# A change to a kernel

A Trainium2 kernel in Tile for eight cores. Each change is traced through the code before it is run; then its result is given, and at the end why.

## The inputs

From the reference program:

~~~python
kernel_name = 'mk_adaln_d1_jaxref_r8_e1b811'
~~~

The reference program's inputs, by name, type and shape, before any split over the cores:

~~~text
L0_attn_embeddings: bfloat16 [16, 256, 128]
L0_attn_guidance_trajectories: bfloat16 [64, 128]
L0_ffn_wqkv: bfloat16 [2, 128, 1536]
L0_ffn_q_scale: bfloat16 [2, 64]
L0_ffn_k_scale: bfloat16 [2, 64]
L0_ffn_wo: bfloat16 [2, 512, 128]
L0_ffn_ln_g: bfloat16 [2, 128]
L0_ffn_ln_b: bfloat16 [2, 128]
L0_ffn_w1: bfloat16 [2, 128, 682]
L0_ffn_b1: bfloat16 [2, 682]
L0_ffn_w2: bfloat16 [2, 341, 128]
L0_ffn_b2: bfloat16 [2, 128]
L0_c: bfloat16 [16, 128]
L0_wmod: bfloat16 [128, 768]
~~~

## The kernel

This version passes the check below. Parts that the changes do not touch are left out, as marked.

~~~python
import numpy as np
import ml_dtypes
import concourse.bass as bass
import concourse.tile as tile
from concourse import mybir
FP = mybir.dt.float32
BF = mybir.dt.bfloat16
HF = mybir.dt.float16
ACT = mybir.ActivationFunctionType
ALU = mybir.AluOpType
AX = mybir.AxisListType
B = 2
S = 256
D = 128
H = 8
HID = 341
CH = [(0, 114), (114, 114), (228, 113)]
# ... lines 18 to 24 left out
def _consts():
    cols = {}
    parts = []
    off = 0
    def add(name, a):
# ... lines 30 to 33 left out
        cols[name] = (off, a.shape[1])
# ... lines 35 to 53 left out
    e0 = off
# ... lines 55 to 77 left out
    sc = base[:, None] ** ((t[None, :] - 128) / 32.0)
    c, s_ = np.cos(fr), np.sin(fr)
    for nm, f in (("tq", np.sqrt(8.0) * sc), ("tk", np.sqrt(8.0) / sc)):
        add(nm, np.tile(np.concatenate([-s_ * f, c * f, s_ * f], 1), (4, 1)))
    add("cen", np.eye(128) - 1.0 / 128)
    add("avg", np.full((128, 128), 1.0 / 128))
    return np.concatenate(parts, 1).astype(np.float16), masks, cols, early, e0
class PB:
    def __init__(self, name, dt=FP):
        self.name, self.dt, self.t, self.left = name, dt, None, 0
# ... lines 88 to 93 stand in the diff
    def __init__(self):
        self.ops = []
        self.need = []
        self.aset = []
        self.cont = []
        self.tag = []
        self.cur = None
        self.avail = {}
# ... lines 102 to 107 stand in the diff
        self.aset.append(aset)
        self.cont.append(cont)
        self.tag.append(self.cur)
    def prepare(self):
        ops = self.ops
        n = len(ops)
        self.preds = preds = [set() for _ in range(n)]
# ... lines 115 to 119 left out
        for i, (eng, cost, fn, r, w) in enumerate(ops):
# ... lines 121 to 125 left out
            for k in w:
# ... lines 127 to 130 left out
                rd = readers.pop(k, [])
# ... lines 132 to 143 left out
    def solve(self, nbank=8, bias=None, choice=None, gamma=0.0, margin=0.0, hold=0.01):
# ... lines 145 to 147 left out
        ops, succ, banks, need, aset = self.ops, self.succ, self.banks, self.need, self.aset
# ... lines 149 to 176 left out
        while len(out) < n:
# ... lines 178 to 181 left out
            for e, lst in ready.items():
                ef = efree[e]
                bs, bi, cands = 1e9, -1, []
# ... lines 185 to 220 left out
            eng = engs[i]
# ... lines 222 to 245 left out
def P_(cols):
    return cols / 1200.0
def V_(cols, rate=1.04, ptr=0):
    return 0.065 + cols * rate / 1000.0 + 0.06 * ptr
def A_(cols, psum=True, ptr=0):
    return (0.05 if psum else 0.093) + cols * 0.000833 + 0.093 * ptr
def kernel(tc: tile.TileContext, ins: dict, outs: list) -> None:
    nc = tc.nc
    pe, dve, act, pool = nc.tensor, nc.vector, nc.scalar, nc.gpsimd
    blob, masks, cols, early, e0 = _consts()
    table = nc.inline_tensor(blob, name="const_blob")
# ... lines 257 to 263 left out
    ):
        def SB(name, shape, dt):
            return wp.tile(list(shape), dt, name=name)
        x = SB("x", [128, 2, 2, D], BF)
        cst = SB("cst", [128, ncol], HF)
        cT = SB("cT", [128, 2], BF)
        wmod = SB("wmod", [128, 6, D], BF)
        G = SB("G", [64, D], BF)
        identb = SB("identb", [128, 128], BF)
# ... lines 273 to 287 stand in the diff
            for hh in range(4):
# ... lines 289 to 294 stand in the diff
            nc.sync.dma_start(
                out=a[:], in_=ins["L0_ffn_wqkv"][l, :, :].rearrange("k (a h r e) -> k a h r e", a=3, h=H, r=2)
            )
            wqkv.append(a)
            if l == 0:
                nc.sync.dma_start(out=cst[:, early:], in_=table[:, early:])
                nc.sync.dma_start(out=identb[:], in_=idb[:, :])
                nc.sync.dma_start(out=msk[:], in_=mtable[:, :])
            wqk.append(SB("wqk%d" % l, [128, 2, 2, 2, 4, 32], BF))
            a = SB("wo%d" % l, [128, 4, D], BF)
            nc.sync.dma_start(out=a[:], in_=ins["L0_ffn_wo"][l, :, :].rearrange("(c p) d -> p c d", p=128))
            wo.append(a)
            a = SB("w1%d" % l, [128, 2 * HID], BF)
            nc.sync.dma_start(out=a[:], in_=ins["L0_ffn_w1"][l, :, :])
            w1.append(a)
            a = SB("w2%d" % l, [114, 3, D], BF)
            nc.sync.dma_start(
                out=a[:, 0:2, :], in_=ins["L0_ffn_w2"][l, 0:228, :].rearrange("(c p) d -> p c d", p=114)
            )
            nc.sync.dma_start(out=a[:113, 2, :], in_=ins["L0_ffn_w2"][l, 228:341, :])
            w2.append(a)
            if l == 0:
                b1v = ins["L0_ffn_b1"][:, :].rearrange("l (h f) -> f (l h)", h=2)
                for c, (c0, cn) in enumerate(CH):
                    nc.sync.dma_start(out=b1b[:cn, :, :, c].rearrange("p l h -> p (l h)"), in_=b1v[c0 : c0 + cn, :])
        ident = C("ident")
        def const(name, v, dt=FP, shape=(128, 1)):
            t = SB(name, shape, dt)
            dve.memset(t[:], v)
            return t
        onescol = const("onescol", 1.0, BF)
        ones = const("ones", 1.0, HF, (128, 128))
        eps = const("eps", 1e-5)
# ... lines 328 to 337 stand in the diff
            for i in range(3):
                dve.memset(vaug[b][i][:, :, 64:65], 1.0)
        G4 = SB("G4", [64, D + 1], HF)
        pool.memset(G4[:, D : D + 1], 0.0)
        O = Plan()
        O.avail = {
            "x": 2.4, "c": 2.8, "wmod": 4.0, "cst0": 4.3, "G": 4.5, "cst1": 4.8, "cols": 8.5, "b1": 16.0, "wqkv0": 6.0, "cst2": 8.2,
            "identb": 8.4, "msk": 8.9, "wo0": 9.6, "w10": 10.0, "w20": 10.6, "wqkv1": 12.0, "wo1": 12.5, "w11": 13.0, "w21": 13.5,
        }
        cpool = [0]
        def T(nm, shape=(128, 2), dt=FP):
            cpool[0] += 1
            return SB("%s_%d" % (nm, cpool[0]), shape, dt)
        def cp(eng, out, in_):
            if eng == "ACT":
                act.copy(out, in_)
            elif eng == "DVE":
                dve.tensor_copy(out, in_)
            else:
                pool.tensor_copy(out, in_)
        def scale(eng, out, in_, s_):
            if eng == "ACT":
                act.mul(out, in_, s_)
            else:
                (dve if eng == "DVE" else pool).tensor_scalar(out, in_, s_, None, ALU.mult)
        def AD(cols):
            return {"ACT": A_(cols), "DVE": V_(cols)}
        def mm(out, l_, r_, start=True, stop=True, **kw):
            pe.matmul(out, l_, r_, start=start, stop=stop, **kw)
        O.cur = "m"
        th, den, om = T("th"), T("den"), T("om")
        scs = [T("sc", dt=BF) for _ in range(3)]
        O("ACT", A_(2, False), lambda: act.activation(th[:], cT[:], ACT.Exp, scale=-1.0), ["c"], ["th"])
# ... lines 371 to 394 stand in the diff
        O("DVE", V_(2), lambda: dve.tensor_scalar(ca06[:], mod1[:, 1, :], 0.6, None, ALU.mult), ["mod1"], ["ca06"])
        cg = T("cg", (128, 2, 2, D), HF)
        dgb = T("dgb", (128, 2, D), HF)
        for b in range(2):
            p_m = PB("p_m")
            for i in range(2):
                dg = T("dg", (128, 128), HF)
                src = ca06[:, b : b + 1] if i == 0 else cgT[:, 0, b : b + 1]
                O(
                    "DVE", V_(128, 0.26, 1), lambda dg=dg, src=src: dve.tensor_scalar(dg[:], ident, src, None, ALU.mult),
# ... lines 405 to 415 left out
        O.cur = "g"
# ... lines 417 to 419 left out
        O("DVE", V_(1), lambda: dve.tensor_scalar(gss[:], gss[:], 1e-16, None, ALU.max), ["gss"], ["gss2"])
        O("ACT", A_(1, False), lambda: act.activation(gl[:], gss[:], ACT.Ln), ["gss2"], ["gl"])
        O("ACT", A_(1, False), lambda: act.activation(grs[:], gl[:], ACT.Exp, scale=-0.5), ["gl"], ["grs"])
        O("DVE", V_(128, 0.26, 1), lambda: dve.tensor_scalar(gn[:], G[:], grs[:], None, ALU.mult), ["grs"], ["gn"])
# ... lines 424 to 426 left out
        O("POOL", 0.5, lambda: pool.tensor_scalar(G4[:, :D], G[:], 0.4, None, ALU.mult), ["G"], ["G4"])
# ... lines 428 to 432 left out
                        "POOL", 0.34, lambda l=l, j=j, g=g: pool.tensor_copy(
                            wqk[l][:, j, g, :, :, :], wqkv[l][:, j, 4 * g : 4 * g + 4, :, :].rearrange("k h r e -> k r h e")
                        ), ["wqkv%d" % l], [("wqk", l, j)],
                    )
        O.cur = "w"
        colT = T("colT", (128, 14))
        O("DVE", {"DVE": V_(14), "ACT": A_(14, False), "POOL": 0.12}, lambda g_: cp(g_, colT[:], colb[:]), ["cols"], ["colT"])
        b1c = T("b1c", (114, 2, 2, 3))
        for l in range(2):
            p_v = PB("p_v")
            def f(l=l, p_v=p_v):
                for hf in range(2):
                    for c, (c0, cn) in enumerate(CH):
                        c1 = hf * HID + c0
                        mm(
                            p_v.t[:cn, hf * 3 + c : hf * 3 + c + 1], w1[l][:, c1 : c1 + cn], colb[:, 10 + l : 11 + l],
                            True, True, skip_group_check=True,
                        )
            O("PE", 0.6, f, ["cols", "w1%d" % l], [p_v])
            def f(l=l, p_v=p_v):
                pb = p_v.t[:, 0:6].rearrange("p (h c) -> p h c", h=2)
# ... lines 454 to 459 stand in the diff
                "POOL", 1.9, lambda l=l: pool.tensor_scalar(w1s[l][:], w1[l][:], colT[:, 8 + l : 9 + l], None, ALU.mult),
                ["colT", "w1%d" % l], ["w1s%d" % l],
            )
        tabs = [T("tab", (128, 2, 2, 512), HF) for l in range(2)]
        for l in range(2):
            for j, nm in ((1, "tk"), (0, "tq")):
                for hf in range(2):
                    src = C(nm)[:, 256:768] if hf == 0 else C(nm)[:, 0:512]
                    O(
                        "DVE", {"DVE": V_(512, 0.26, 1), "ACT": A_(512, False, 1), "POOL": 1.53},
                        lambda g_, l=l, j=j, hf=hf, src=src: scale(
# ... lines 471 to 488 left out
                    "DVE", bcols, lambda i=i: dve.tensor_scalar(
                        dst[:, b, i, :], src[:, b, i, :], mv[:, i, 0:1], rs[:, i : i + 1], ALU.subtract, ALU.mult
                    ), [(tg, "rs", b), (tg, "mv", b)], [(tg, "n", b, i)],
                )
        def front(b):
# ... lines 494 to 497 left out
            def f():
                for i in range(2):
                    mm(p_d.t[:, :256], xn[:, b, i, :], d[i], i == 0, i == 1)
# ... lines 501 to 504 left out
            O("DVE", V_(256, 1.04, 1), lambda: dve.tensor_scalar(difT[:], p_d.t[:, :256], m1, None, ALU.mult), [p_d, "mod1"], [("difT", b)])
            def f():
                for t in range(2):
                    ts = slice(t * 128, t * 128 + 128)
                    mm(p_dm.t[:, 128 + t : 129 + t], sqd[:, ts], onescol[:])
            O("PE", 0.06, f, [("sqd", b)], [p_dm])
            def f():
                for t in range(2):
                    ts = slice(t * 128, t * 128 + 128)
                    mm(p_dm.t[:, t * 64 : t * 64 + 64], difT[:, ts], gnT[:])
            O("PE", 0.11, f, [("difT", b), "gnT"], [p_dm])
            def f():
                for t in range(2):
                    for i in range(2):
                        mm(p_t.t[:, t * 128 : t * 128 + 128], d[i][:, t * 128 : t * 128 + 128], xn[:, b, i, :], i == 0, i == 1)
# ... lines 520 to 523 left out
            K = lambda *n: [(k, b) for k in n]
            O("DVE", V_(2), lambda: dve.tensor_scalar(msafe[:], mag2(), 1e-18, None, ALU.max), [p_dm], K("msafe"))
            O("DVE", V_(2), lambda: dve.tensor_scalar(val[:], mag2(), 1e-12, None, ALU.is_gt), [p_dm], K("val"))
# ... lines 527 to 531 left out
                "DVE", V_(128), lambda: dve.tensor_reduce(
                    dm[:], p_dm.t[:, :128].rearrange("p (k g) -> p k g", k=2), AX.X, ALU.max, negate=True
                ), [p_dm], K("dm"),
            )
            O("DVE", V_(2), lambda: dve.scalar_tensor_tensor(inv2[:], inv[:], 2.0, val[:], ALU.mult, ALU.mult), K("inv", "val"), K("inv2"))
            O("DVE", V_(2), lambda: dve.tensor_mul(nb[:], dm[:], inv2[:]), K("dm", "inv2"), K("nb"))
            for t in range(2):
                O(
                    "ACT", 0.385, lambda t=t: act.activation(
                        e[:, b, t, :], p_dm.t[:, t * 64 : t * 64 + 64], ACT.Exp, bias=nb[:, t : t + 1],
                        scale=inv2[:, t : t + 1], accum_out=esum[:, t : t + 1],
                    ), [p_dm] + K("nb", "inv2"), K("e"),
                )
            O("DVE", V_(2), lambda: dve.tensor_scalar(t1[:], ex[:], 1.0, None, ALU.add), K("ex"), K("t1"))
            O("DVE", V_(16), lambda: dve.reciprocal(t1[:], t1[:]), K("t1"), K("t2"))
            O("DVE", V_(2), lambda: dve.tensor_scalar(mw[:], t1[:], 2.0, -1.0, ALU.mult, ALU.add), K("t2"), K("mw"))
            O("DVE", V_(2), lambda: dve.scalar_tensor_tensor(alpha[:], mw[:], 0.5, inv2[:], ALU.mult, ALU.mult), K("mw", "inv2"), K("alpha"))
            O("POOL", 0.12, lambda: pool.tensor_copy(z[:, b, :, D : D + 1], mw[:, :, None]), K("mw"), K("z"))
            for t in range(2):
                O(
                    "DVE", V_(128, 1.04, 1), lambda t=t: dve.scalar_tensor_tensor(
                        z[:, b, t, :D], p_t.t[:, t * 128 : t * 128 + 128], alpha[:, t : t + 1], cg[:, b, 0, :], ALU.mult, ALU.mult
                    ), [p_t] + K("alpha", "cg"), K("z"),
# ... lines 555 to 558 left out
                    "DVE", 0.2, lambda t=t: dve.tensor_scalar(
                        eb[:, b, t, :], e[:, b, t, :], esum[:, t : t + 1], mw[:, t : t + 1], ALU.mult, ALU.mult
                    ), K("es", "mw"), K("eb"),
                )
            p_u, p_o = PB("p_u"), PB("p_o")
            w = [C("wp0"), C("wp1")]
            def f():
                for i in range(2):
                    mm(p_u.t[:64, 0:256], eb[:, b, i, :], w[i], i == 0, i == 1)
# ... lines 568 to 571 left out
            def f():
                for t in range(2):
                    for i in range(2):
                        mm(pv_()[:, t, :], w[i][:, t * 128 : t * 128 + 128], z[:, b, i, :], t == 0 and i == 0, False, skip_group_check=True)
            O("PE", P_(516), f, K("z") + ["cst1"], [p_o], need=2)
            def f():
                for t in range(2):
                    mm(pv_()[:, t, :], U[:, t * 128 : t * 128 + 128], G4[:], False, True, skip_group_check=True)
            O("PE", P_(258), f, K("U") + ["G4"], [p_o])
            ws, tr = T("ws"), T("tr", (128, 2, D))
            O("DVE", V_(2), lambda: dve.tensor_scalar(ws[:], pv_()[:, :, D], 1e-8, None, ALU.max), [p_o], K("ws"))
            O("DVE", V_(16), lambda: dve.reciprocal(ws[:], ws[:]), K("ws"), K("ws2"))
            for t in range(2):
                O(
                    "DVE", V_(128, 1.04, 1), lambda t=t: dve.scalar_tensor_tensor(
                        tr[:, t, :], pv_()[:, t, :D], ws[:, t : t + 1], cg[:, b, 1, :], ALU.mult, ALU.mult
                    ), [p_o] + K("ws2", "cg"), [("tr", b, t)],
                )
                O("DVE", V_(128), lambda t=t: dve.tensor_add(x1[:, b, t, :], tr[:, t, :], x[:, b, t, :]), [("tr", b, t)], [("x1", b, t)])
            layernorm(x1, hn, b, "y", lambda i: [("x1", b, i)], 0.28)
# ... lines 592 to 602 stand in the diff
                pp_ = ph(slice(64, 128))
                act.activation(
# ... lines 605 to 621 stand in the diff
        X_ = [[T("X", (128, 2, 512), HF) for j in range(2)] for b in range(2)]
        mAB = [[[T("mAB", (128, 2, 2, 256), HF) for h in range(2)] for j in range(2)] for b in range(2)]
        P__ = [T("P", (128, 4, 512), HF) for b in range(2)]
# ... lines 625 to 638 stand in the diff
                sq, lss, rb, X = sq_[b][j], lss_[b][j], rb_[b][j], X_[b][j]
                px = [PB("p_qk") for _ in range(2)]
                for hf in range(2):
                    def f(hf=hf, j=j, px=px):
                        for g in range(2):
                            mm(px[hf].t[:, g * 256 : g * 256 + 256], wqk[l][:, j, g, hf, :, :], xs)
                    O("PE", P_(512), f, [xk, ("wqk", l, j)], [px[hf]], need=3 - hf, cont=hf == 1)
                    O("ACT", A_(512), lambda hf=hf, sq=sq, px=px: act.activation(sq[:, hf, :], px[hf].t[:], ACT.Square), [px[hf]], [("sq", b, j, hf)])
                p_r = PB("p_r")
# ... lines 648 to 660 left out
                for hf in range(2):
                    O(
                        "DVE", V_(512), lambda hf=hf, X=X, rb=rb, px=px: dve.scalar_tensor_tensor(
                            X[:, hf, :], rb[:], 1e12, px[hf].t[:], ALU.min, ALU.mult
                        ), [px[hf], ("rb", b, j)], [("X", b, j, hf)],
                    )
                    def f(g_, hf=hf, X=X, j=j):
                        xin = X[:, hf, :].rearrange("p (g t) -> p g t", g=2)
                        tb = tabs[l][:, j, hf, :].rearrange("p (r t) -> p r t", r=2)
                        (dve if g_ == "DVE" else pool).tensor_tensor(
# ... lines 671 to 692 stand in the diff
                for ab in range(2):
                    for par in range(2):
                        for hh in range(4):
                            hs = slice(32 * hh, 32 * hh + 32)
                            if par == 0:
                                rhs = mr[hs, ab, None, :, :].broadcast_to([32, 2, 2, 128])
                            else:
                                rhs = mr[hs, ab, 1, None, :].broadcast_to([32, 4, 128])
                            mm(
                                pss[hh].t[64 * par : 64 * par + 64, :], idr[hs, ab, :], rhs, ab == 0, False,
# ... lines 703 to 721 stand in the diff
                        mt_in[b][:, 32 * hh : 32 * hh + 4], pss[hh].t.rearrange("p (k n) -> p k n", k=4), AX.X, ALU.max, negate=True
                    ), [pss[hh]], [("mt", b)],
                )
            p_mt = PB("p_mt", BF)
            O("PE", P_(128), lambda: pe.transpose(p_mt.t[:, :128], mt_in[b][:], identb[:]), [("mt", b), "identb"], [p_mt, ("pmt", b)], cont=True)
            O("DVE", V_(128, 0.52), lambda: dve.tensor_copy(mT[:], p_mt.t[:, :128]), [p_mt], [("mT", b)])
            O.cur = (b, l + 1, "st")
            pst = [PB("p_st%d" % hh) for hh in range(4)]
            def f():
                for ab in range(2):
                    for typ in (1, 0):
                        for hh in range(4):
                            hs = slice(32 * hh, 32 * hh + 32)
                            ov = pst[hh].t.rearrange("p (g w q) -> p g w q", g=2, w=4)
                            w0, nw = (1, 3) if typ else (0, 1)
                            mm(
                                ov[:, :, w0 : w0 + nw, :], mr[hs, ab, typ, :],
# ... lines 739 to 755 stand in the diff
                        for hh in range(4):
                            hs = slice(32 * hh, 32 * hh + 32)
                            mm(
                                pst[hh].t[:, g * 256 + p_ * 128 : g * 256 + p_ * 128 + 128],
                                C("selm%d" % (2 * g + p_))[hs, :], mT[hs, :],
                                False, True, tile_position=(32 * hh, 0), skip_group_check=True,
                            )
            O("PE", P_(512) + 0.11, f, [("mT", b)], pst)
            for hh in range(4):
# ... lines 765 to 767 left out
            for p_ in range(2):
                for g in range(2):
                    p_o = PB("p_o2")
                    def f(p_=p_, g=g, p_o=p_o):
                        for hh in range(4):
                            for par in range(2):
                                ki = 0 if p_ == 0 else 1 + par
                                q0 = g * 256 + 128 * p_ + 64 * par
                                mm(
                                    p_o.t[64 * par : 64 * par + 64, hh * 65 : hh * 65 + 65],
                                    P[:, hh, q0 : q0 + 64], vaug[b][ki][:, 4 * g + hh, :], tile_position=(0, 64 * par),
                                )
                    O("PE", 0.3, f, [("P", b)] + vk, [p_o])
# ... lines 781 to 791 stand in the diff
                for g in range(2):
                    def f(p_=p_, p_t=p_t, g=g):
                        for c in range(2 * g, 2 * g + 2):
                            pe.transpose(p_t.t[:, c * 128 : c * 128 + 128], on[:, p_, 2 * c : 2 * c + 2, :], ident)
                    O("PE", P_(256), f, [("on", b, p_, g)], [p_t])
                O(
                    "ACT", AD(512), lambda g_, p_=p_, p_t=p_t: cp(
                        g_, oT[:, :, 128 * p_ : 128 * p_ + 128], p_t.t[:, :512].rearrange("p (c t) -> p c t", c=4)
# ... lines 800 to 823 stand in the diff
            O("PE", P_(256), lambda: mm(p_c.t[:, :256], C("cen"), xs), [("xs", 2 * l + 1, b), "cst2"], [p_c], need=2)
            O("ACT", A_(256), lambda: act.activation(csq[:], p_c.t[:, :256], ACT.Square), [p_c], K("csq"))
            O("PE", P_(256), lambda: mm(p_var.t[:, :256], C("avg"), csq[:]), K("csq"), [p_var], cont=True)
            O("ACT", A_(256, True, 1), lambda: act.activation(lnv[:], p_var.t[:, :256], ACT.Ln, bias=eps[:, 0:1]), [p_var], K("lnv"), aset="L")
            O("ACT", A_(256, False), lambda: act.activation(rst[:], lnv[:], ACT.Exp, scale=-0.5), K("lnv"), K("rst"), aset="L")
            O("DVE", V_(256), lambda: dve.tensor_mul(h[:], p_c.t[:, :256], rst[:]), [p_c] + K("rst"), K("h"))
        def ffn_b(l, b):
            h, hid = h_[b], hid_[b]
            K = lambda *n: [(k, b) for k in n]
            for c, (c0, cn) in enumerate(CH):
                p_g = PB("p_gg")
                ga = ga_[b][c]
                def f(p_g=p_g, c0=c0, cn=cn):
                    mm(p_g.t[:cn, :256], w1s[l][:, HID + c0 : HID + c0 + cn], h[:])
                    mm(p_g.t[:cn, 256:], w1s[l][:, c0 : c0 + cn], h[:])
                O("PE", P_(512), f, K("h") + ["w1s%d" % l], [p_g])
                O(
                    "ACT", A_(256, True, 1), lambda p_g=p_g, ga=ga, c=c, cn=cn: act.activation(
                        ga[:cn, :], p_g.t[:cn, :256], ACT.Gelu, bias=b1c[:cn, l, 1, c : c + 1]
                    ), [p_g, "b1c%d" % l], [("ga", b, c)], aset="G",
                )
                O(
                    "DVE", V_(256, 1.04, 1), lambda p_g=p_g, ga=ga, c=c, cn=cn: dve.scalar_tensor_tensor(
# ... lines 847 to 878 stand in the diff
                ), [p_z], K("mine"),
            )
        for b in range(2):
            O.cur = (b, 0)
            front(b)
        for l in range(2):
            for b in range(2):
                attention(l, b)
                O.cur = (b, l + 1, "fa")
# ... lines 888 to 891 left out
        for b in range(2):
            O.cur = "tail"
            O("Q", 1.46, lambda b=b: cc.remote_dma_broadcast_einops(
                every[:, b, :, :], mine[b][:], remote_sem=cc.sems[b], repeat="R p f -> S p R f"
# ... lines 896 to 904 left out
        with tc.collective(replica_groups=[list(range(8))], shared_outs=[every[:]], sems=2) as cc:
            with tc.manual_schedule(engines={ET.PE, ET.DVE, ET.Activation, ET.Pool}):
                cur = "L"
                for i in order:
                    _, cost, fn, r, w = O.ops[i]
                    eng = engs[i]
                    for k in w:
                        if isinstance(k, PB) and k.t is None:
                            k.t = pp.tile([128, 512 if k.dt == FP else 1024], k.dt, tag="s", name=k.name, bufs=8)
                    if eng == "ACT" and O.aset[i] not in (None, cur):
                        cur = O.aset[i]
# ... lines 916 to 921 stand in the diff
                        fn()
            ov = outs[0][:, :, :].rearrange("(r b) (p i) d -> p b r (i d)", r=8, i=2)
            for b in sorted(range(2), key=lambda b: [i for i in order].index(next(i for i in order if ("bc", b) in O.ops[i][4]))):
                cc.wait_inc(cc.sems[b], 16, acquire=[every[:, b, :, :]])
                nc.sync.dma_start(out=ov[:, b, :, :], in_=every[:, b, :, :])
~~~

## The check

Each version is built for the chip and then run in the instruction-level simulator with its race detector on. The run must end, and the outputs must be finite and agree with the reference within bounds. A version can fail by a data race, a semaphore race, a deadlock, NaN or inf, wrong values, a read of memory that it has not written, or a refusal by the build. The simulator fills memory that was never written with NaN and refuses most reads of bytes that still belong to an earlier tile. Tile gives a tile its slot at its first write; tiles of one tag take their slots in the order in which the code first writes them, while other ready work may be reordered; a deadlock over slots is found when the kernel is built.

## Change 1, to the kernel above

~~~diff
--- before.py
+++ after.py
@@ -88,6 +88,7 @@
 BIAS = {}
 CHOICE = {}
 ORDER = None
+FILL = {}
 ENGINES = {}
 LAT = {"PE": 0.2, "DVE": 0.13, "ACT": 0.14, "POOL": 0.16, "Q": 1.0, "Q2": 1.4}
 class Plan:
@@ -102,6 +103,8 @@
         self.base = None
     def __call__(self, eng, cost, fn, r=(), w=(), need=0, aset=None, cont=False):
         if not isinstance(cost, dict):
+            if eng == "PE" and isinstance(self.cur, tuple) and self.cur[1] > 0:
+                cost *= 0.64
             cost = {eng: cost}
         self.ops.append((eng, cost, fn, list(r), list(w)))
         self.need.append(need)
@@ -273,15 +276,16 @@
         msk = SB("msk", [128, 640], BF)
         nc.sync.dma_start(out=x[:], in_=x_in[:, :, :].rearrange("b (p i) d -> p b i d", i=2))
         nc.scalar.dma_start(out=cT[:], in_=ins["L0_c"][:, :].rearrange("b k -> k b"))
-        nc.scalar.dma_start(out=wmod[:], in_=ins["L0_wmod"][:, :].rearrange("k (s d) -> k s d", s=6))
+        nc.sync.dma_start(out=wmod[:], in_=ins["L0_wmod"][:, :].rearrange("k (s d) -> k s d", s=6))
         act.preload_act_table_set("natural_log_exp_and_others")
-        nc.sync.dma_start(out=cst[:, :e0], in_=table[:, :e0])
+        nc.gpsimd.dma_start(out=cst[:, :e0], in_=table[:, :e0])
         nc.sync.dma_start(out=G[:], in_=ins["L0_attn_guidance_trajectories"][:, :])
         nc.sync.dma_start(out=cst[:, e0:early], in_=table[:, e0:early])
         def C(name):
             o, n = cols[name]
             return cst[:, o : o + n]
         colb = SB("colb", [128, 14], BF)
+        b2row = SB("b2row", [1, D], BF)
         b1b = SB("b1b", [114, 2, 2, 3], BF)
         for q, nm in enumerate(("q_scale", "k_scale")):
             src = ins["L0_ffn_" + nm][:, :].rearrange("l (f e) -> e (l f)", f=2)
@@ -289,6 +293,7 @@
                 nc.gpsimd.dma_start(out=colb[32 * hh : 32 * hh + 32, 4 * q : 4 * q + 4], in_=src)
         for q, nm in enumerate(("ln_g", "ln_b", "b2")):
             nc.gpsimd.dma_start(out=colb[:, 8 + 2 * q : 10 + 2 * q], in_=ins["L0_ffn_" + nm][:, :].rearrange("l d -> d l"))
+        nc.gpsimd.dma_start(out=b2row[:], in_=ins["L0_ffn_b2"][1:2, :])
         wqkv, wqk, wo, w1, w2 = [], [], [], [], []
         for l in range(2):
             a = SB("wqkv%d" % l, [128, 3, H, 2, 32], BF)
@@ -328,10 +333,10 @@
         tiny = const("tiny", 6e-20)
         ln256 = const("ln256", float(np.log(256.0)))
         one = const("one", 1.0, BF, (1, 1))
-        xT = SB("xT", [128, 2, S], FP)
-        xsh = [SB("xsh%d" % i, [128, 2, S], HF) for i in range(4)]
+        xsh = [SB("xsh%d" % i, [128, 2, S + 1], HF) for i in range(4)]
         for t in xsh:
-            dve.memset(t[64:128, :, 0:1], 0.0)
+            pool.memset(t[64:128, :, 0:1], 0.0)
+            pool.memset(t[0:64, :, S : S + 1], 0.0)
         mt_in = [const("mtin%d" % b, 0.0, BF, (128, 128)) for b in range(2)]
         vaug = [[SB("vaug%d%d" % (b, i), [128, H, 65], HF) for i in range(3)] for b in range(2)]
         for b in range(2):
@@ -371,24 +376,29 @@
         O("DVE", V_(2), lambda: dve.tensor_scalar(den[:], th[:], 1.0, None, ALU.add), ["th"], ["den"])
         O("DVE", V_(16), lambda: dve.reciprocal(den[:], den[:]), ["den"], ["den2"])
         O("DVE", V_(2), lambda: dve.tensor_mul(om[:], den[:], cT[:]), ["den2"], ["om0"])
+        p_c, p_k = PB("p_c"), PB("p_cg")
         for q in range(3):
             O("DVE", V_(2), lambda q=q: dve.tensor_copy(scs[q][:], om[:]), ["om%d" % q], ["sc%d" % q])
             if q < 2:
                 O("DVE", V_(2), lambda q=q: dve.tensor_sub(om[:], om[:], scs[q][:]), ["sc%d" % q], ["om%d" % (q + 1)])
-        p_c = PB("p_c")
+                def f(q=q):
+                    for k, s in enumerate((0, 1, 3, 4)):
+                        mm(p_c.t[:, 2 * k : 2 * k + 2], wmod[:, s, :], scs[q][:], q == 0 and k == 0, q == 1, skip_group_check=True)
+                O("PE", 0.12, f, ["wmod", "sc%d" % q], [p_c])
         for q in range(3):
             def f(q=q):
-                for s in range(6):
-                    mm(p_c.t[:, 2 * s : 2 * s + 2], wmod[:, s, :], scs[q][:], q == 0 and s == 0, q == 2, skip_group_check=True)
-            O("PE", 0.35, f, ["wmod", "sc%d" % q], [p_c])
-        modT, mod1 = T("modT", (128, 6, 2)), T("mod1", (128, 6, 2))
-        pcv = lambda: p_c.t[:, 0:12].rearrange("p (s b) -> p s b", s=6)
-        O("DVE", V_(12), lambda: dve.tensor_scalar(mod1[:], pcv(), 1.0, None, ALU.add), [p_c], ["mod1"])
-        O("DVE", V_(12), lambda: dve.tensor_copy(modT[:], pcv()), [p_c], ["modT"])
+                for k, s in enumerate((2, 5)):
+                    mm(p_k.t[:, 2 * k : 2 * k + 2], wmod[:, s, :], scs[q][:], q == 0 and k == 0, q == 2, skip_group_check=True)
+            O("PE", 0.07, f, ["wmod", "sc%d" % q], [p_k])
+        modT, mod1, gate = T("modT", (128, 4, 2)), T("mod1", (128, 4, 2)), T("gate", (128, 2, 2))
+        pcv = lambda: p_c.t[:, 0:8].rearrange("p (s b) -> p s b", s=4)
+        O("DVE", V_(8), lambda: dve.tensor_scalar(mod1[:], pcv(), 1.0, None, ALU.add), [p_c], ["mod1"])
+        O("DVE", V_(8), lambda: dve.tensor_copy(modT[:], pcv()), [p_c], ["modT"])
+        O("DVE", V_(4), lambda: dve.tensor_copy(gate[:], p_k.t[:, 0:4].rearrange("p (s b) -> p s b", s=2)), [p_k], ["gate"])
         sgn, cgT, ca06 = T("sgn", (128, 2, 2)), T("cgT", (128, 2, 2)), T("ca06")
-        O("DVE", V_(4), lambda: dve.tensor_scalar(sgn[:], modT[:, 2:6:3, :], 0.0, None, ALU.is_ge), ["modT"], ["sg0"])
+        O("DVE", V_(4), lambda: dve.tensor_scalar(sgn[:], gate[:], 0.0, None, ALU.is_ge), ["gate"], ["sg0"])
         O("DVE", V_(4), lambda: dve.tensor_scalar(sgn[:], sgn[:], 2.0, -1.0, ALU.mult, ALU.add), ["sg0"], ["sg1"])
-        O("DVE", V_(4), lambda: dve.tensor_mul(cgT[:], sgn[:], modT[:, 2:6:3, :]), ["sg1"], ["cg0"])
+        O("DVE", V_(4), lambda: dve.tensor_mul(cgT[:], sgn[:], gate[:]), ["sg1"], ["cg0"])
         O(
             "DVE", V_(4), lambda: dve.scalar_tensor_tensor(cgT[:], cgT[:], 0.25, sgn[:], ALU.max, ALU.mult), ["cg0"], ["cgT"],
         )
@@ -454,6 +464,26 @@
                 for sl, n in ((slice(0, 2), 114), (slice(2, 3), 113)):
                     dve.tensor_add(b1c[:n, l, :, sl], pb[:n, :, sl], b1b[:n, l, :, sl])
             O("DVE", 0.14, f, [p_v, "b1"], ["b1c%d" % l])
+        gbB = T("gbB", (128, 2, D), HF)
+        w2g = [T("w2g", (114, 3, D), HF) for b in range(2)]
+        b2g = [T("b2g", (1, D), HF) for b in range(2)]
+        p_gb = PB("p_gb")
+        for b in range(2):
+            O(
+                "DVE", V_(128, 0.26, 1), lambda b=b: dve.tensor_scalar(dgb[:, b, :], ident, cgT[:, 1, b : b + 1], None, ALU.mult),
+                ["cgT", "cst0"], [("dgb", b)],
+            )
+            O("PE", P_(128), lambda b=b: mm(p_gb.t[:, 128 * b : 128 * b + 128], ones[:], dgb[:, b, :]), [("dgb", b)], [p_gb])
+        O(
+            "ACT", AD(256), lambda g_: cp(g_, gbB[:], p_gb.t[:, :256].rearrange("p (b d) -> p b d", b=2)), [p_gb], ["gbB"],
+        )
+        for b in range(2):
+            O(
+                "POOL", {"POOL": 0.85, "DVE": V_(384, 0.52)}, lambda g_, b=b: (dve if g_ == "DVE" else pool).tensor_tensor(
+                    w2g[b][:], w2[1][:], gbB[:114, b, None, :].broadcast_to([114, 3, D]), ALU.mult
+                ), ["gbB", "w21"], [("w2g", b)],
+            )
+            O("POOL", 0.3, lambda b=b: pool.tensor_tensor(b2g[b][:], b2row[:], gbB[0:1, b, :], ALU.mult), ["gbB", "cols"], [("b2g", b)])
         w1s = [T("w1s", (128, 2 * HID), HF) for l in range(2)]
         for l in range(2):
             O(
@@ -592,11 +622,11 @@
             p_h = PB("p_h", HF)
             for t in range(2):
                 O("PE", P_(128), lambda t=t: pe.transpose(p_h.t[:, t * 128 : t * 128 + 128], hn[:, b, t, :], ident), [("y", "n", b, t)], [p_h])
-            sc_, bi = mod1[:, 4, b : b + 1], modT[:, 3, b : b + 1]
+            sc_, bi = mod1[:, 3, b : b + 1], modT[:, 2, b : b + 1]
             ph = lambda sl: p_h.t[sl, :256].rearrange("p (i t) -> p i t", i=2)
             O(
                 "DVE", V_(256, 1.04, 2), lambda: dve.tensor_scalar(
-                    xsh[0][:64, b, :].rearrange("p (t i) -> p i t", i=2), ph(slice(0, 64)), sc_[:64, :], bi[:64, :], ALU.mult, ALU.add
+                    xsh[0][:64, b, :S].rearrange("p (t i) -> p i t", i=2), ph(slice(0, 64)), sc_[:64, :], bi[:64, :], ALU.mult, ALU.add
                 ), [p_h], [("xs", 0, b)],
             )
             def f():
@@ -605,17 +635,12 @@
                     xsh[0][64:128, b, 1:256:2], pp_[:, 0, :], ACT.Identity, scale=sc_[64:128, :], bias=bi[64:128, :]
                 )
                 act.activation(
-                    xsh[0][64:128, b, 2:256:2], pp_[:, 1, :127], ACT.Identity, scale=sc_[64:128, :], bias=bi[64:128, :]
+                    xsh[0][64:128, b, 2:257:2], pp_[:, 1, :], ACT.Identity, scale=sc_[64:128, :], bias=bi[64:128, :]
                 )
             O("ACT", 0.68, f, [p_h], [("xs", 0, b)])
-            O(
-                "DVE", V_(256, 1.04, 2), lambda: dve.tensor_scalar(
-                    xT[:, b, :].rearrange("p (t i) -> p i t", i=2), ph(slice(0, 128)), sc_, bi, ALU.mult, ALU.add
-                ), [p_h], [("xT", b)],
-            )
         idr = msk[:, 0:128].rearrange("p (a q) -> p a q", a=2)
         mr = msk[:, 128:640].rearrange("p (a t k) -> p a t k", a=2, t=2)
-        rot_ = [T("rot", (128, 2, 2, 512), HF) for b in range(2)]
+        rot_ = [T("rot", (128, 2, 512), HF) for b in range(2)]
         sq_ = [[T("sq", (128, 2, 512), BF) for j in range(2)] for b in range(2)]
         lss_ = [[T("lss", (128, 512)) for j in range(2)] for b in range(2)]
         rb_ = [[T("rb", (128, 512)) for j in range(2)] for b in range(2)]
@@ -625,14 +650,28 @@
         on_ = [T("on", (128, 2, H, 64), HF) for b in range(2)]
         oT_ = [T("oT", (128, 4, 256), HF) for b in range(2)]
         mT_ = [T("mT", (128, 128), BF) for b in range(2)]
-        def shift(n, b):
+        def residual(n, b, p_y):
+            w = xsh[n][:, b, :]
+            def f():
+                mm(p_y.t[0:64, :256], ident[:, 0:64], w[:, 0:S], True, False, tile_position=(0, 0), skip_group_check=True)
+                mm(p_y.t[64:128, :256], ident[:, 64:128], w[:, 1 : S + 1], True, False, tile_position=(0, 64), skip_group_check=True)
+            O("PE", P_(256) + 0.1, f, [("xs", n, b)], [p_y])
+        def advance(n, b, p_y, bias=None):
             dst = xsh[n]
-            ce = {"POOL": 0.35, "ACT": A_(256, False), "DVE": V_(256)}
-            O("POOL", ce, lambda g: cp(g, dst[:64, b, :], xT[:64, b, :]), [("xT", b)], [("xs", n, b)])
-            O("ACT", ce, lambda g: cp(g, dst[64:128, b, 1:], xT[64:128, b, :255]), [("xT", b)], [("xs", n, b)])
+            ce = {"ACT": A_(256, True, 1 if bias is not None else 0), "DVE": V_(256, 1.04, 1 if bias is not None else 0)}
+            def move(g, sl, c0):
+                o, i = dst[sl, b, c0 : c0 + S], p_y.t[sl, :256]
+                if bias is None:
+                    cp(g, o, i)
+                elif g == "ACT":
+                    act.activation(o, i, ACT.Identity, bias=bias[sl, :])
+                else:
+                    dve.tensor_scalar(o, i, bias[sl, :], None, ALU.add)
+            O("DVE", ce, lambda g: move(g, slice(0, 64), 0), [p_y], [("xs", n, b)])
+            O("ACT", ce, lambda g: move(g, slice(64, 128), 1), [p_y], [("xs", n, b)])
         def attention(l, b):
             xk = ("xs", 2 * l, b)
-            xs = xsh[2 * l][:, b, :]
+            xs = xsh[2 * l][:, b, :S]
             rot, P, on, oT, mT = rot_[b], P__[b], on_[b], oT_[b], mT_[b]
             for j in (1, 0):
                 O.cur = (b, l + 1, "qk"[j])
@@ -671,22 +710,30 @@
                             mAB[b][j][hf][:], xin[:, None, :, :].broadcast_to([128, 2, 2, 256]),
                             tb[:, :, None, :].broadcast_to([128, 2, 2, 256]), ALU.mult,
                         )
-                    O("DVE", {"DVE": V_(1024, 0.52), "POOL": 2.07}, f, [("X", b, j, hf), ("tab", l, j, hf)], [("mAB", b, j)])
+                    O("DVE", {"DVE": V_(1024, 0.52), "POOL": 2.07}, f, [("X", b, j, hf), ("tab", l, j, hf)], [("mAB", b, j, hf)])
+                if j == 0:
+                    continue
                 O(
                     "DVE", {"DVE": V_(1024, 0.52), "POOL": 2.07}, lambda g, j=j: (dve if g == "DVE" else pool).tensor_add(
-                        rot[:, j, :, :], mAB[b][j][0].rearrange("p r g t -> p r (g t)"), mAB[b][j][1].rearrange("p r g t -> p r (g t)")
-                    ), [("mAB", b, j)], [("rot", b, j)],
+                        rot[:], mAB[b][j][0].rearrange("p r g t -> p r (g t)"), mAB[b][j][1].rearrange("p r g t -> p r (g t)")
+                    ), [("mAB", b, j, 0), ("mAB", b, j, 1)], [("rot", b, j)],
                 )
             O.cur = (b, l + 1, "v")
-            for i, t0 in enumerate((0, 64, 128)):
+            for i, t0 in ((0, 0), (2, 128)):
                 p = PB("p_v2")
                 O("PE", P_(512), lambda p=p, t0=t0: mm(p.t[:], xs[:, t0 : t0 + 128], wqkv[l][:, 2, :, :, :]), [xk, "wqkv%d" % l], [p])
                 O(
                     "ACT", AD(512), lambda g_, p=p, i=i: cp(g_, vaug[b][i][:, :, 0:64], p.t.rearrange("p (h d) -> p h d", h=H)),
                     [p], [("vaug", b, i)],
                 )
-            def rv(j, hh, r, g, t0, n):
-                return rot[32 * hh : 32 * hh + 32, j, r, g * 256 + t0 : g * 256 + t0 + n]
+            def f():
+                nc.sync.dma_start(out=vaug[b][1][0:64, :, :], in_=vaug[b][0][64:128, :, :])
+                nc.sync.dma_start(out=vaug[b][1][64:128, :, :], in_=vaug[b][2][0:64, :, :])
+            O("Q2", 0.7, f, [("vaug", b, 0), ("vaug", b, 2)], [("vaug", b, 1)])
+            def rk(hh, r, g, t0, n):
+                return rot[32 * hh : 32 * hh + 32, r, g * 256 + t0 : g * 256 + t0 + n]
+            def rq(m, hh, r, g, t0, n):
+                return mAB[b][0][m][32 * hh : 32 * hh + 32, r, g, t0 : t0 + n]
             O.cur = (b, l + 1, "s")
             pss = [PB("p_s%d" % hh) for hh in range(4)]
             def f():
@@ -703,19 +750,20 @@
                                 tile_position=(32 * hh, 64 * par), skip_group_check=True,
                             )
             O("PE", P_(1024) + 0.11, f, [("X", b, 0, 1), ("X", b, 1, 1), "msk"], pss)
-            def f():
-                for g in range(2):
-                    for p_ in range(2):
-                        for r in range(2):
-                            for par in range(2):
-                                for hh in range(4):
-                                    k0 = 0 if p_ == 0 else 64 + 64 * par
-                                    mm(
-                                        pss[hh].t[64 * par : 64 * par + 64, g * 256 + p_ * 128 : g * 256 + p_ * 128 + 128],
-                                        rv(0, hh, r, g, 128 * p_ + 64 * par, 64), rv(1, hh, r, g, k0, 128),
-                                        False, r == 1, tile_position=(32 * hh, 64 * par), skip_group_check=True,
-                                    )
-            O("PE", P_(1024) + 0.11, f, [("rot", b, 0), ("rot", b, 1)], pss)
+            for m in range(2):
+                def f(m=m):
+                    for g in range(2):
+                        for p_ in range(2):
+                            for r in range(2):
+                                for par in range(2):
+                                    for hh in range(4):
+                                        k0 = 0 if p_ == 0 else 64 + 64 * par
+                                        mm(
+                                            pss[hh].t[64 * par : 64 * par + 64, g * 256 + p_ * 128 : g * 256 + p_ * 128 + 128],
+                                            rq(m, hh, r, g, 128 * p_ + 64 * par, 64), rk(hh, r, g, k0, 128),
+                                            False, m == 1 and r == 1, tile_position=(32 * hh, 64 * par), skip_group_check=True,
+                                        )
+                O("PE", P_(1024) + 0.11, f, [("mAB", b, 0, m), ("rot", b, 1)], pss)
             for hh in range(4):
                 O(
                     "DVE", V_(512), lambda hh=hh: dve.tensor_reduce(
@@ -739,17 +787,18 @@
                                 idr[hs, ab, None, None, :].broadcast_to([32, 2, nw, 64]),
                                 ab == 0 and typ == 1, False, tile_position=(32 * hh, 0), skip_group_check=True,
                             )
-            O("PE", P_(1024) + 0.11, f, [("rot", b, 1), ("rot", b, 0)], pst, need=5)
-            def f():
-                for g in range(2):
-                    for q0, n, k0 in ((0, 128, 0), (128, 64, 64), (192, 64, 128)):
-                        for r in range(2):
-                            for hh in range(4):
-                                mm(
-                                    pst[hh].t[:, g * 256 + q0 : g * 256 + q0 + n], rv(1, hh, r, g, k0, 128), rv(0, hh, r, g, q0, n),
-                                    False, False, tile_position=(32 * hh, 0), skip_group_check=True,
-                                )
-            O("PE", P_(1024) + 0.11, f, [("rot", b, 0), ("rot", b, 1)], pst)
+            O("PE", P_(1024) + 0.11, f, [("rot", b, 1), ("X", b, 0, 1)], pst, need=5)
+            for m in range(2):
+                def f(m=m):
+                    for g in range(2):
+                        for q0, n, k0 in ((0, 128, 0), (128, 64, 64), (192, 64, 128)):
+                            for r in range(2):
+                                for hh in range(4):
+                                    mm(
+                                        pst[hh].t[:, g * 256 + q0 : g * 256 + q0 + n], rk(hh, r, g, k0, 128), rq(m, hh, r, g, q0, n),
+                                        False, False, tile_position=(32 * hh, 0), skip_group_check=True,
+                                    )
+                O("PE", P_(1024) + 0.11, f, [("mAB", b, 0, m), ("rot", b, 1)], pst)
             def f():
                 for g in range(2):
                     for p_ in range(2):
@@ -781,11 +830,15 @@
                     rd = T("rd", (128, 4))
                     pv = lambda p_o=p_o: p_o.t[:, :260].rearrange("p (h d) -> p h d", h=4)
                     O("DVE", V_(32), lambda pv=pv, rd=rd: dve.reciprocal(rd[:], pv()[:, :, 64]), [p_o], [("rd", b, p_, g)])
-                    O(
-                        "DVE", V_(256), lambda pv=pv, rd=rd, p_=p_, g=g: dve.tensor_tensor(
-                            on[:, p_, 4 * g : 4 * g + 4, :], pv()[:, :, :64], rd[:, :, None].broadcast_to([128, 4, 64]), ALU.mult
-                        ), [p_o, ("rd", b, p_, g)], [("on", b, p_, g)],
-                    )
+                    def f(e_, pv=pv, rd=rd, p_=p_, g=g):
+                        if e_ == "DVE":
+                            dve.tensor_tensor(
+                                on[:, p_, 4 * g : 4 * g + 4, :], pv()[:, :, :64], rd[:, :, None].broadcast_to([128, 4, 64]), ALU.mult
+                            )
+                        else:
+                            for h in range(4):
+                                act.mul(on[:, p_, 4 * g + h, :], pv()[:, h, :64], rd[:, h : h + 1])
+                    O("DVE", {"DVE": V_(256), "ACT": 0.8}, f, [p_o, ("rd", b, p_, g)], [("on", b, p_, g)])
             O.cur = (b, l + 1, "o")
             for p_ in range(2):
                 p_t = PB("p_ot", HF)
@@ -800,24 +853,23 @@
                     ), [p_t], [("oT", b, p_)],
                 )
             p_y = PB("p_y")
+            residual(2 * l, b, p_y)
             for p_ in range(2):
                 def f(p_=p_):
                     for c in range(4):
                         ts = slice(128 * p_, 128 * p_ + 128)
-                        mm(p_y.t[:, ts], wo[l][:, c, :], oT[:, c, ts], c == 0, c == 3)
+                        mm(p_y.t[:, ts], wo[l][:, c, :], oT[:, c, ts], False, c == 3, skip_group_check=True)
                 O("PE", P_(512), f, [("oT", b, p_), "wo%d" % l], [p_y])
-            O("DVE", V_(256), lambda: dve.tensor_add(xT[:, b, :], xT[:, b, :], p_y.t[:, :256]), [p_y, ("xT", b)], [("xT", b)])
-            shift(2 * l + 1, b)
+            advance(2 * l + 1, b, p_y)
         csq_ = [T("csq", (128, 256), BF) for b in range(2)]
         lnv_ = [T("lnv", (128, 256)) for b in range(2)]
         rst_ = [T("rst", (128, 256)) for b in range(2)]
         h_ = [T("h", (128, 256), HF) for b in range(2)]
         hid_ = [T("hid", (114, 3, 256), HF) for b in range(2)]
         ga_ = [[T("ga", (114, 256), HF) for c in range(3)] for b in range(2)]
-        xo_ = [T("xo", (128, 256), HF) for b in range(2)]
         mine = [SB("mine%d" % b, [128, 2 * D], BF) for b in range(2)]
         def ffn_a(l, b):
-            xs = xsh[2 * l + 1][:, b, :]
+            xs = xsh[2 * l + 1][:, b, :S]
             p_c, p_var = PB("p_cen"), PB("p_var")
             K = lambda *n: [(k, b) for k in n]
             csq, lnv, rst, h = csq_[b], lnv_[b], rst_[b], h_[b]
@@ -847,32 +899,37 @@
                         hid[:cn, c, :], p_g.t[:cn, 256:], b1c[:cn, l, 0, c : c + 1], ga[:cn, :], ALU.add, ALU.mult
                     ), [p_g, ("ga", b, c), "b1c%d" % l], [("hid", b, c)],
                 )
-            p_y = PB("p_y2")
+            n = 2 * l + 1
+            if l == 0:
+                p_y = PB("p_y2")
+                residual(n, b, p_y)
+                for c, (c0, cn) in enumerate(CH):
+                    O(
+                        "PE", P_(256), lambda c=c, cn=cn: mm(
+                            p_y.t[:, :256], w2[l][:cn, c, :], hid[:cn, c, :], False, c == 2, skip_group_check=True
+                        ), [("hid", b, c), "w2%d" % l], [p_y],
+                    )
+                advance(n + 1, b, p_y, colT[:, 12 + l : 13 + l])
+                return
+            p_z = PB("p_z")
+            def f():
+                w = xsh[n][:, b, :]
+                for i in range(2):
+                    for hf in range(2):
+                        mm(
+                            p_z.t[:, 128 * i + 64 * hf : 128 * i + 64 * hf + 64], w[:, i + hf : i + hf + 255 : 2],
+                            dgb[:, b, 64 * hf : 64 * hf + 64], i == 0 and hf == 0, False, skip_group_check=True,
+                        )
+                    mm(p_z.t[:, 128 * i : 128 * i + 128], ones[0:1, :], b2g[b][:], False, False, skip_group_check=True)
+            O("PE", P_(512), f, [("xs", n, b), ("dgb", b), ("b2g", b)], [p_z])
             for c, (c0, cn) in enumerate(CH):
-                O(
-                    "PE", P_(256), lambda c=c, cn=cn: mm(p_y.t[:, :256], w2[l][:cn, c, :], hid[:cn, c, :], c == 0, c == 2),
-                    [("hid", b, c), "w2%d" % l], [p_y],
-                )
-            if l == 0:
-                O(
-                    "DVE", V_(256, 1.04, 1), lambda: dve.scalar_tensor_tensor(
-                        xT[:, b, :], p_y.t[:, :256], colT[:, 12 + l : 13 + l], xT[:, b, :], ALU.add, ALU.add
-                    ), [p_y, ("xT", b)], [("xT", b)],
-                )
-                shift(2, b)
-                return
-            xo = xo_[b]
-            O(
-                "DVE", V_(256, 1.04, 1), lambda: dve.scalar_tensor_tensor(
-                    xo[:], p_y.t[:, :256], colT[:, 12 + l : 13 + l], xT[:, b, :], ALU.add, ALU.add
-                ), [p_y, ("xT", b)], K("xo"),
-            )
-            p_z = PB("p_z")
-            O("DVE", V_(128, 0.26, 1), lambda: dve.tensor_scalar(dgb[:, b, :], ident, cgT[:, 1, b : b + 1], None, ALU.mult), ["cgT"], K("dgb"))
-            def f():
-                for i in range(2):
-                    mm(p_z.t[:, 128 * i : 128 * i + 128], xo[:, i:256:2], dgb[:, b, :])
-            O("PE", P_(256), f, K("xo", "dgb"), [p_z])
+                def f(c=c, cn=cn):
+                    for i in range(2):
+                        mm(
+                            p_z.t[:, 128 * i : 128 * i + 128], hid[:cn, c, i:256:2], w2g[b][:cn, c, :], False, c == 2,
+                            skip_group_check=True,
+                        )
+                O("PE", P_(256), f, [("hid", b, c), ("w2g", b)], [p_z])
             O(
                 "DVE", V_(256), lambda: dve.tensor_add(
                     mine[b][:], p_z.t[:, :256], x1[:, b, :, :].rearrange("p i d -> p (i d)")
@@ -916,6 +973,11 @@
                         act.preload_act_table_set("gelu_and_others" if cur == "G" else "natural_log_exp_and_others")
                     if fn is None:
                         continue
+                    if i in FILL:
+                        t = next(k for k in w if isinstance(k, PB)).t
+                        o = t[:] if t.shape[1] == 512 else None
+                        for q in range(FILL[i] if o is not None else 0):
+                            mm(t[:, 0:128], ident, C("d0")[:, 0:128], skip_group_check=True)
                     if len(cost) > 1:
                         fn(eng)
                     else:
~~~

### Trace

**Step 1. Inventory, in diff order.**
- `FILL = {}` is added, and PE costs are scaled by 0.64 when `cur[1] > 0`.
- The `wmod` DMA moves to sync and the first `cst` DMA to gpsimd.
- New tile `b2row` [1,128] BF, with its DMA.
- `xT` is removed. `xsh` widens to S+1 columns, with Pool memsets of column 0 (high half) and column S (low half).
- The modulation is split into banks `p_c` (s = 0,1,3,4; two terms) and `p_k` (s = 2,5; three terms). `gate` is new.
- New `gbB`, `w2g`, `b2g` and bank `p_gb`; the `dgb` writes move earlier.
- `front`: indices into `mod1`/`modT` change, and one ACT write is longer.
- `rot` holds K only; Q is used as two unsummed halves in `mAB`.
- `shift` becomes `residual` (PE) plus `advance`.
- `vaug[b][1]` is filled by two sync DMAs.
- Score matmuls loop over `m`; `on` gets an ACT variant.
- `ffn_b` is rewritten for both layers; the emission loop gets a FILL block.

**Step 2. Cost and FILL.** `cost *= 0.64` applies to plain numbers only, since dict costs skip the branch. `if i in FILL` is never true with an empty dict, so `C("d0")` is never evaluated. These lines emit no instruction; the first only alters the planner's order.

**Step 3. Modulation.** For q=0, k=0 the matmul has start True and clears the bank's bits. k=1..3 write columns 2..7 with the bits clear, so they overwrite. q=1 accumulates, and stop comes at q==1. `p_k` is a separate bank with its own start at q=0, k=0, so neither start clears the other's bits; the Trainium skill's PSUM page makes that clear bank-wide. Slots 0,1,2,3 now mean s=0,1,3,4. `mod1[:, 3]` is therefore s=4 and `modT[:, 2]` is s=3, matching the old `mod1[:, 4]` and `modT[:, 3]`. `gate` carries s=2 and s=5, as the slice `2:6:3` did. Dropping the third bf16 term for these four leaves about 16 mantissa bits, which is small beside fp16 activations.

**Step 4. `xsh` columns.** Does every read column have a writer? In tile 0, the low half gets 0..255 from DVE. The high half gets 1,3,…,255 and 2,4,…,256: `2:257:2` has 128 elements, equal to `pp_[:, 1, :]`. Tiles 1 to 3 get low 0..255 and high 1..256 from `move`. Low column 256 and high column 0 are memset to zero. All 257 columns on all partitions are written.

**Step 5. `residual`.** Output rows 0:64 use `w[:, 0:S]` with identity columns 0..63; rows 64:128 use `w[:, 1:S+1]`, where high row d, column t+1 holds token t. Both give the unshifted value. Each has start True, but they write quadrants 0,1 and 2,3 respectively, so the second does not clear the first's bits. The `wo` matmuls follow with start False over all four quadrants and accumulate. Tile position (0,64) with K=128 and M=64 matches the output's start partition 64. `advance` moves rows 0:64 and 64:128 by DVE/ACT, never Pool, so its PSUM read is legal. The bias `colT[:, 12]` is fp32 [64,1] per half.

**Step 6. Q halves.** `rot` is now [128,2,512], and its add writes the whole tile from the j=1 halves. For j=0, `continue` skips only the sum. `rq(m, …)` reads `mAB[b][0][m][hs, r, g, t0:t0+n]`, written by the multiply under key `("mAB", b, 0, m)`. Looping m=0,1 sums K·(A+B) in PSUM, equal to the old product. Nothing uses start True after the mask matmul. Each hh keeps its own bank, so different row tiles stay apart.

**Step 7. `vaug[b][1]`.** It must hold tokens 64..191. Rows 0:64 come from `vaug[b][0][64:128]` (tokens 64..127), rows 64:128 from `vaug[b][2][0:64]` (tokens 128..191). The ones column is copied too, from written bytes. Both DMAs are SBUF to SBUF in one dtype, legal on sync. The handling of "Q2" in `solve` lies in omitted lines, although `LAT` already names it.

**Step 8. Last layer, `p_z`.** For i=1, hf=1 the slice is `2:257:2`, 128 columns, and `dgb` columns 64..127 pick only high rows, so the token is 2p+1. i=0, hf=0 is the single start; later column ranges find clear bits and overwrite. The bias matmul has K=1: `ones[0:1, :]` and `b2g` [1,128]. `hid[:cn, c, i:256:2]` has 128 columns. The algebra gate·(x + b2 + hid·w2) holds.

**Step 9. `gbB`.** `ones` times a diagonal gives cgT[d] on every partition. The second start at columns 128..255 clears bits but not the first block's data, and neither block accumulates further. `b2g` reads row 0 of `gbB` and `b2row`, both written.

**Step 10. `w2g` source.** The new instruction is
`w2g[b][:], w2[1][:], gbB[:114, b, None, :].broadcast_to([114, 3, D])`.
Who writes all of `w2[1]`, [114,3,128]? The first DMA writes `a[:, 0:2, :]`: 114 partitions, chunks 0 and 1. The second writes `a[:113, 2, :]`: partitions 0..112 of chunk 2. HID = 341 = 114+114+113, so partition 113 of chunk 2 has no source row.

Does a memset cover it? The tile is made by `SB("w2%d" % l, …)` directly before those DMAs, and no printed line fills it. The earlier reads used `w2[l][:cn, c, :]` with cn=113 for c=2, so the gap was never touched. The new read takes the whole tile: 128 BF elements at partition 113 that nothing wrote, for b=0 and again for b=1, on Pool or DVE alike.

**Step 11. Does it matter?** The product puts NaN into `w2g[b][113, 2, :]`. The consumer uses `w2g[b][:cn, c, :]` with cn=113, so that row never reaches `p_z`, and the output values would be right. The check, however, counts a read of unwritten memory as a failure by itself. The passing code avoids the same gap elsewhere: `for sl, n in ((slice(0, 2), 114), (slice(2, 3), 113))` splits the `b1c` add so that row 113 of chunk 2 is not read.

**Step 12. Remaining places.** The ACT form of `on` multiplies four [128,64] blocks by `rd[:, h:h+1]`, legal from PSUM. Space falls where `xT`, half of `rot` and `xo` go, against small additions.

**Step 13. Weighing.** Banks, slices, shapes and algebra hold where printed. The one fault is certain on every schedule: the full-tile multiply reads row 113 of chunk 2 of `w2[1]`, which no printed line writes. It could be reported as NaN on the way, since the product is NaN; the read itself comes first. A pass remains possible only if an unconsumed NaN row is tolerated or an omitted line fills the row. The forecast is a refusal at that unwritten read.

Verdict before the run: it reads memory that it has not written, or goes out of bounds (chance of passing: 22 in 100).

### Result

The version read memory that it had not written, or went out of bounds.

~~~text
concourse.bass_interp.WorkerFailure: Worker process crashed during simulation: 1 (exit code 1), 2 (exit code 1), 3 (exit code 1), 4 (exit code 1), 5 (exit code 1), 6 (exit code 1), 7 (exit code 1), 8 (exit code 1)
Worker 1 raised RuntimeError: Attempt to read data for sbuf tensor w21_152 (id: 25) accessed memory that's partially uninitialized
(The other workers' errors are in this exception's `raised`, and on stderr.)
~~~

## Trying a fix

Step 10 names this fault: `w21_152` is `w2[1]`, and the uninitialized part is partition 113 of chunk 2. The repair reads only DMA-written rows; splitting at 114 and 113 matches the matmul's `cn` and the existing `b1c` split.

~~~diff
--- before.py
+++ after.py
@@ -479,9 +479,10 @@
         )
         for b in range(2):
-            O(
-                "POOL", {"POOL": 0.85, "DVE": V_(384, 0.52)}, lambda g_, b=b: (dve if g_ == "DVE" else pool).tensor_tensor(
-                    w2g[b][:], w2[1][:], gbB[:114, b, None, :].broadcast_to([114, 3, D]), ALU.mult
-                ), ["gbB", "w21"], [("w2g", b)],
-            )
+            def f(g_, b=b):
+                for sl, n, k in ((slice(0, 2), 114, 2), (slice(2, 3), 113, 1)):
+                    (dve if g_ == "DVE" else pool).tensor_tensor(
+                        w2g[b][:n, sl, :], w2[1][:n, sl, :], gbB[:n, b, None, :].broadcast_to([n, k, D]), ALU.mult
+                    )
+            O("POOL", {"POOL": 0.85, "DVE": V_(384, 0.52)}, f, ["gbB", "w21"], [("w2g", b)])
             O("POOL", 0.3, lambda b=b: pool.tensor_tensor(b2g[b][:], b2row[:], gbB[0:1, b, :], ALU.mult), ["gbB", "cols"], [("b2g", b)])
         w1s = [T("w1s", (128, 2 * HID), HF) for l in range(2)]
~~~

The two products cover exactly the rows that the two DMAs write, and the last-layer matmuls read chunk 2 only up to row 112, so no gap is read or passed on. No space is added; each b gains one instruction on the same engine. The run stopped before the final matmuls, so a hidden fault in values, ordering of the `vaug` copies or banks remains the main risk. The printed algebra and flags speak for a pass. Chance of passing: 80 in 100.

The patched version passed the check.

The run passes the check, so no second fault stood behind the first there; the patched version was not run on a chip. The patch cures the fault: the rows read are now exactly those that the two DMAs write. It gives up the single whole-tile product, at one more instruction per `b`. The folding of the gate into `w2g` stays whole.

## Why change 1 failed

The rule, that memory never written may as a rule not be read, comes from the stated check, and it counts the read itself, whether or not a result uses the row. Before the change the same partial DMA was harmless, because the reader was `w2[l][:cn, c, :]` with `cn` = 113 for `c` = 2.

On a chip, which has no such check, the unwritten row should not change the outputs (not run). The product is elementwise per partition, and the matmul takes `w2g[b][:cn, c, :]` with cn=113, so the stray row reaches no output.

The trace in hindsight. The forecast was right. Steps 10 and 11 decided it, and both hold. Step 7 left the "Q2" handling in `solve` to omitted lines, and step 10 rested on no omitted line filling the row; the message settles the second. Step 13's doubt, that an unconsumed row might be tolerated, is settled by the refusal. The patched version changes only that multiply and passes, so the check found no fault in the places that steps 3 to 9 closed.

To carry over. When a change replaces sliced reads of a partly loaded tile by one whole-tile operation, compare the rows each DMA fills with the full shape; a remainder chunk that is one row short counts even if no result uses that row.
